# A change to a kernel

A Trainium2 kernel in raw Bass. Each change is traced through the code before it is run; then its result is given, and at the end why.

## The inputs

The reference program's inputs, by name, type and shape:

~~~text
L0_attn_x: float32 [16, 256, 128]
L0_attn_phazor_init_re: float32 [128]
L0_attn_phazor_init_im: float32 [128]
L0_attn_phazor_angle: float32 [128]
L0_attn_ln_minus_ln_phazor_abs: float32 [128]
L0_attn_last_conv_re: float32 [128]
L0_attn_last_conv_im: float32 [128]
L0_attn_ln_phazor_scale: float32 [128]
L0_ffn_router: float32 [128, 8]
L0_ffn_experts_gate: float32 [8, 128, 64]
L0_ffn_experts_up: float32 [8, 128, 64]
L0_ffn_experts_down: float32 [8, 64, 128]
L0_ffn_shared_gate: float32 [128, 128]
L0_ffn_shared_up: float32 [128, 128]
L0_ffn_shared_down: float32 [128, 128]
L1_attn_gamma: float32 [128]
L1_attn_w_q: float32 [128, 1024]
L1_attn_w_kv: float32 [128, 2048]
L1_attn_null_kv: float32 [16, 4, 64]
L1_attn_q_scale: float32 [64]
L1_attn_k_scale: float32 [64]
L1_attn_w_out: float32 [1024, 128]
L1_ffn_router_w: float32 [128, 4]
L1_ffn_router_b: float32 [4]
L1_ffn_load_balancer: float32 [4]
L1_ffn_sw_w1: float32 [128, 512]
L1_ffn_sw_w3: float32 [128, 512]
L1_ffn_sw_w2: float32 [512, 128]
L1_ffn_me_eq_w: float32 [128, 128]
L1_ffn_me_eq_b: float32 [128]
L1_ffn_me_wv: float32 [128, 128]
L1_ffn_me_bv: float32 [128]
L1_ffn_me_wo: float32 [128, 128]
L1_ffn_me_bo: float32 [128]
L1_ffn_me_c1w: float32 [128, 256]
L1_ffn_me_c1b: float32 [256]
L1_ffn_me_c2w: float32 [256, 128]
L1_ffn_me_c2b: float32 [128]
L1_ffn_ce_syn_w: float32 [128, 128]
L1_ffn_ce_syn_b: float32 [128]
L1_ffn_ce_wv: float32 [128, 128]
L1_ffn_ce_bv: float32 [128]
L1_ffn_ce_wo: float32 [128, 128]
L1_ffn_ce_bo: float32 [128]
L1_ffn_ce_n1g: float32 [128]
L1_ffn_ce_n1b: float32 [128]
L1_ffn_ce_f1w: float32 [128, 256]
L1_ffn_ce_f1b: float32 [256]
L1_ffn_ce_f2w: float32 [256, 128]
L1_ffn_ce_f2b: float32 [128]
L1_ffn_ce_n2g: float32 [128]
L1_ffn_ce_n2b: float32 [128]
L1_ffn_ce_gen_w: float32 [128, 128]
L1_ffn_ce_gen_b: float32 [128]
L1_ffn_ml_w1: float32 [128, 512]
L1_ffn_ml_b1: float32 [512]
L1_ffn_ml_w2: float32 [512, 128]
L1_ffn_ml_b2: float32 [128]
~~~

## The kernel

This version passes the check below. Parts that the changes do not touch are left out, as marked.

~~~python
from contextlib import ExitStack
import numpy as np
from concourse import mybir
F32 = mybir.dt.float32
F32R = mybir.dt.float32r
I32 = mybir.dt.int32
U32 = mybir.dt.uint32
ALU = mybir.AluOpType
ACT = mybir.ActivationFunctionType
AX_X = mybir.AxisListType.X
P = 128
EPS = 1e-5
TWO_PI = 6.283185307179586
# ... lines 14 to 23 left out
a_mix.9 l_u.3 a_scores.6 a_mix.10 l_hg.3 l_hu.3 a_oT.4 l_c.3 a_mix.11 l_g.4 a_scores.7 a_mix.12 l_hg.4 l_hc.3
a_mix.13 l_u.4 l_hu.4 a_oT.5 a_mix.14 l_down.0 a_mix.15 l_down.1 a_oT.6 a_oT.7 a_oT.8 l_dstats l_end l_down.2 l_astats l_down.3
# ... lines 26 to 35 stand in the diff
    def __init__(self, sem, per):
        self.sem, self.per = sem, per
    def at(self, g, n=None):
        return g * self.per + (self.per if n is None else n)
class Norm:
    def __init__(self, sb, signal, name, more=0, twice=False):
# ... lines 42 to 45 left out
        self.steps = signal(name + "_steps", 13 + more)
        self.rooted = signal(name + "_rooted", 1)
        self.scale, self.add = (1.0 + EPS, EPS * EPS) if twice else (1.0, EPS)
def program(nc, a, out):
    x = a["L0_attn_x"]
    B, L, D = x.shape
    SEQ = 2
    G = B // SEQ
    T = SEQ * L // P
    N = T * P
    H, DH, NULLS = 16, 64, 2
    E0 = a["L0_ffn_router"].shape[1]
    HID0 = a["L0_ffn_experts_gate"].shape[2] * E0
    J0 = HID0 // P
    I1 = a["L1_ffn_sw_w1"].shape[1]
    J1 = I1 // P
    E1 = a["L1_ffn_router_w"].shape[1]
    assert D == P and L == 2 * P and T == 4 and N == 512 and E0 == 8 and G >= 4
    start = 2.0 ** (-2.0 ** (-1.0))
    SLOPES = [start * start ** i for i in range(H)]
    MID = P // 2 - 1
    STEEP = 2
    LOW = 32
    with ExitStack() as ctx:
        def sb(name, shape, dt=F32):
            return ctx.enter_context(nc.sbuf_tensor(name, shape, dt))
        def sem(name):
            return ctx.enter_context(nc.semaphore(name))
        def signal(name, per):
            return Signal(sem(name), per)
        bank = [ctx.enter_context(nc.psum_tensor(f"bank{i}", [P, 512], F32)) for i in range(8)]
# ... lines 77 to 83 left out
        ident = sb("ident", [P, P])
        causal = sb("causal", [P, P])
# ... lines 86 to 92 stand in the diff
        conv_b = sb("conv_b", [P, L])
        conv_c = sb("conv_c", [P, L])
        decay_row = sb("decay_row", [P, N])
        vec = sb("vec", [P, 40])
        slope = sb("slope", [P, H])
        bias_k0 = sb("bias_k0", [P, H])
        bias_k0b = sb("bias_k0b", [P, STEEP])
        bias_k1 = sb("bias_k1", [P, H])
        bias_null = sb("bias_null", [P, T, H, NULLS])
        qk_scale = sb("qk_scale", [P, 1])
        w0_router = split_weight("w0_router", E0)
        w0_gate = split_weight("w0_gate", HID0 + P)
        w0_up = split_weight("w0_up", HID0 + P)
        w0_down = sb("w0_down", [P, J0 + 1, P])
        w_q = split_weight("w_q", H * DH)
        w_kv = split_weight("w_kv", 2 * H * DH)
        w_out = sb("w_out", [P, H * DH // P, P])
        w_nk = split_weight("w_nk", H * NULLS)
        w_nv = sb("w_nv", [H * NULLS, P])
        w1_router = sb("w1_router", [P, 8])
        b1_router = sb("b1_router", [P, 8])
        w_sw1 = sb("w_sw1", [P, I1])
        w_sw3 = sb("w_sw3", [P, I1])
        w_sw2 = sb("w_sw2", [P, J1, P])
        w_me = sb("w_me", [P, 2 * P])
        w_c2 = sb("w_c2", [P, 2, P])
        w_ce = sb("w_ce", [P, P])
        w_f1 = sb("w_f1", [P, 2 * P])
        w_f2 = sb("w_f2", [P, 2, P])
        w_gen = sb("w_gen", [P, P])
# ... lines 123 to 129 left out
        row_res = sb("row_res", [P, P])
        row_out = sb("row_out", [P, E1, P])
        xin = sb("xin", [P, T, D])
# ... lines 133 to 156 left out
        coef0 = sb("coef0", [LOW + E0, N], F32R)
# ... lines 158 to 164 left out
        val_flat = sb("val", [P, T * H * (DH + 1) + P - DH - 1])
        val = val_flat[:, 0:T * H * (DH + 1)].rearrange("p (t h d) -> p t h d", t=T, h=H)
# ... lines 167 to 171 left out
        mixed = sb("mixed", [P, T, H * DH])
# ... lines 173 to 198 left out
        col = {n: vec[:, i:i + 1] for i, n in enumerate(vlist)}
        c1b = vec[:, 26:28]
        f1b = vec[:, 28:30]
        nk_rows = mixed[0:32, 0, 0:64]
        nv_rows = mixed[0:32, 0, 64:128]
        qs_row = mixed[0:32, 0, 128:192]
# ... lines 205 to 207 left out
        nv_z = mixed[0:32, 0, 448:576]
        par_i = sb("par_i", [32, 2], I32)
        par = mixed[0:32, 0, 576:578]
        nk_ss = mixed[0:32, 0, 578:580]
        nk_zT = mixed[:, 0, 640:672]
        nv_zT = mixed[:, 0, 672:704]
        nv_pad = mixed[:, 1, 0:256].rearrange("p (c r) -> p c r", c=8)
        me_raw = [mixed[:, 2, 128 * i:128 * i + 128] for i in range(3)]
        me_c1 = mixed[:, 2, 384:640]
        me_p1 = mixed[:, 2, 640:896]
        me_p2 = mixed[:, 3, 0:256]
        ce_raw = [mixed[:, 3, 256 + 128 * i:384 + 128 * i] for i in range(3)]
        ce_v2 = mixed[:, 3, 640:768]
        time = kT[:, 0, 0:L + 1]
# ... lines 222 to 224 left out
        rpow = kT[:, 4, 0:L + 1]
        part_a = kT[:, 5, 0:L + 1]
        part_b = kT[:, 6, 0:L + 1]
        wT = [kT[:, 7, 128 * i:128 * i + 128] for i in range(4)] + [qT[:, 7, 128 * i:128 * i + 128] for i in range(3)]
        wqT = qT[:, 0:2, :].rearrange("p a (c n) -> p (a c) n", n=P)
        colb = [qT[:, 2, 128 * i:128 * i + 128] for i in range(3)]
        row_tmp = [qT[:, 3, 128 * i:128 * i + 128] for i in range(4)]
        lb_row = qT[:, 4, 0:8]
        w0_gate_raw = unit_flat[:, 0:HID0 + P]
        w0_up_raw = unit_flat[:, HID0 + P:2 * (HID0 + P)]
        w0_router_raw = unit_flat[:, 2 * (HID0 + P):2 * (HID0 + P) + E0]
        w_q_raw = unit_flat[:, 5 * N:5 * N + H * DH]
# ... lines 237 to 242 stand in the diff
        loaded3 = sem("loaded3")
        made = sem("made")
        pool_made = sem("pool_made")
# ... lines 246 to 254 stand in the diff
        all_set = sem("all_set")
        dve_passed = sem("dve_passed")
        pool_passed = sem("pool_passed")
        x_loaded = signal("x_loaded", 16)
        stored = signal("stored", 16)
        n_x = Norm(sb, signal, "n_x")
        n_y = Norm(sb, signal, "n_y", more=1)
# ... lines 262 to 276 left out
        def use(kind, t=0, k=0):
            return ring.index((kind, t, k))
        l_turned = signal("l_turned", 3)
        l_conv = signal("l_conv", 6)
# ... lines 281 to 283 left out
        l_pick = signal("l_pick", 10 + 2 * T)
        l_coefd = signal("l_coefd", 1)
        l_exp = signal("l_exp", 1)
        l_g = signal("l_g", J0 + 1)
        l_u = signal("l_u", J0 + 1)
        l_c = signal("l_c", J0)
        l_tanh = signal("l_tanh", J0 + 1)
        l_hg = signal("l_hg", J0 + 1)
        l_hu = signal("l_hu", J0 + 1)
        l_hc = signal("l_hc", J0)
        l_down = signal("l_down", T)
# ... lines 295 to 337 left out
        f_e = signal("f_e", T)
        f_bias = signal("f_bias", 5)
# ... lines 340 to 347 stand in the diff
            for name, *rest in S:
                if name.lower() in steps:
# ... lines 350 to 362 left out
        def first(g):
            return known(g) and g == 0
        xv = x.rearrange("(g s) (b p) d -> g p (s b) d", s=SEQ, p=P)
        ov = out.rearrange("(g s) (b p) d -> g p (s b) d", s=SEQ, p=P)
        column = lambda v: v.rearrange("(p a) -> p a", a=1)
# ... lines 368 to 431 stand in the diff
                load_x(i + 2)
                store(i - 1)
# ... lines 434 to 436 left out
            sp.wait_ge(stored.sem, stored.at(G))
        @block.gpsimd
        def _(pool):
            n = [0]
# ... lines 441 to 491 stand in the diff
                                       conv[:, 2 + k, :].rearrange("p (s t) -> p s t", s=SEQ),
                                       w[:].unsqueeze(1).to_broadcast([P, SEQ, L]), ALU.mult).then_inc(l_gain.sem, 1)
            def keep_x2(g):
                if not first(g):
                    pool.wait_ge(n_o.steps.sem, n_o.steps.at(g - 1))
                pool.wait_ge(n_d.steps.sem, n_d.steps.at(g))
                pool.sem_inc(pool_passed, 1)
# ... lines 499 to 516 left out
            def weigh_biases(g):
# ... lines 518 to 522 left out
                for e in range(1, E1):
                    if e == E1 - 1:
                        pool.wait_ge(f_bias.sem, f_bias.at(g, e))
                    pool.tensor_tensor(terms[e - 1], row_out[:, e, :].unsqueeze(1).to_broadcast([P, T, D]),
                                       pick1[:, 0, :, e:e + 1].to_broadcast([P, T, D]), ALU.mult).then_inc(f_bias.sem, 1)
                    if e > 1:
# ... lines 529 to 535 stand in the diff
                "f_bias": weigh_biases, "f_end_stats": root(n_f),
            })
        @block.scalar
        def _(act):
            n = [0]
# ... lines 541 to 558 stand in the diff
                made_by(act.activation(nv_zT, bank[0][:, 32:64], ACT.Copy))
                for i in range(2):
                    made_by(act.activation(wT[4 + i], bank[0][:, 128 * (i + 1):128 * (i + 2)], ACT.Copy))
                for k in range(2):
                    act.wait_ge(pe_made, k + 2)
                    made_by(act.activation(wqT[:, 4 * k:4 * k + 4, :], bank[1 + k][:].rearrange("p (c n) -> p c n", n=P), ACT.Copy))
                act.wait_ge(pe_made, 4)
                for i in range(3):
                    made_by(act.activation(wT[i], bank[7][:, 128 * i:128 * i + 128], ACT.Copy))
            def s_fold1():
                act.wait_ge(pe_made, 6)
                made_by(act.activation(me_p1, bank[1][:, 0:256], ACT.Copy))
            def s_fold2():
                act.wait_ge(pe_made, 7)
                made_by(act.activation(me_p2, bank[1][:, 256:512], ACT.Copy))
            def s_fold3():
# ... lines 575 to 666 left out
            def f_ce_apply(g):
                act.wait_ge(f_ce.sem, f_ce.at(g, 2))
                act.activation(ce_T, bank[6][:], ACT.Copy).then_inc(f_cec.sem, 1)
# ... lines 670 to 672 left out
            def f_ce2_apply(g):
# ... lines 674 to 679 stand in the diff
                "a_scores": score_exps, "a_ot": out_cols,
# ... lines 681 to 684 left out
        def _(dve):
            n = [0]
            def link(i):
                n[0] += 1
                i.then_inc(made, 1)
                dve.wait_ge(made, n[0])
            def split(w, full):
                link(V.tensor_copy(w.hi, full))
                link(V.tensor_tensor(w.lo, full, w.hi.bitcast(F32), ALU.subtract))
            V = nc.vector
            def s_phase():
                dve.wait_ge(act_made, 1)
                link(V.tensor_tensor(col["z"], col["decay"], col["scale"], ALU.mult))
# ... lines 698 to 704 stand in the diff
                    link(V.tensor_scalar(turns, frac, ROUND, None, ALU.add))
# ... lines 706 to 715 stand in the diff
                link(V.tensor_scalar(conv_a[:], part_a[:, 0:L], col["gate"], None, ALU.mult))
# ... lines 717 to 804 stand in the diff
                for t in range(T):
                    V.bn_stats(norm.six[:, t, :], tile(t)).then_inc(s.sem, 1)
                dve.wait_ge(s.sem, s.at(g, 4))
                dve.sem_inc(dve_passed, 1)
# ... lines 809 to 811 left out
                V.tensor_scalar(norm.var[:], norm.mv[:, :, 1], norm.scale, norm.add, ALU.mult, ALU.add).then_inc(s.sem, 1)
            def apply(norm, g, dst, tile):
                dve.wait_ge(norm.rooted.sem, norm.rooted.at(g))
                for t in range(T):
                    V.tensor_scalar(dst[:, t, :], tile(t), norm.mv[:, t, 0:1], norm.rstd[:, t:t + 1],
                                    ALU.subtract, ALU.mult).then_inc(norm.steps.sem, 1)
            def add_residual(norm, g, dst, normed, res):
# ... lines 819 to 829 stand in the diff
                                    bank[7][:].rearrange("p (s t) -> p s t", s=SEQ),
                                    w[:, 0:L].unsqueeze(1).to_broadcast([P, SEQ, L]), ALU.mult).then_inc(l_conv.sem, 1)
                for k in range(2):
                    dve.wait_ge(l_conv.sem, l_conv.at(g, 1 + k))
                    V.tensor_tensor_scan(conv[:, 2 + k, :], decay_row[:], conv[:, k, :], 0.0, ALU.mult, ALU.add).then_inc(l_conv.sem, 1)
            def e_sum(g):
# ... lines 836 to 841 left out
            def l_turn2(g):
                dve.wait_ge(l_turned.sem, l_turned.at(g, 2))
                stats(n_y, g, lambda t: bank[3][:, t * P:(t + 1) * P])
            def l_res(g):
# ... lines 846 to 1038 left out
            def f_end(g):
                apply(n_f, g, x4m, lambda t: x4m[:, t, :])
# ... lines 1041 to 1048 stand in the diff
                "a_null": a_null, "a_ss": a_sums, "a_u": a_units,
                "a_nexp": a_nexp_, "a_mix": a_mixes, "a_o": a_out_, "a_end": a_end,
# ... lines 1051 to 1055 left out
        def _(pe):
            mm = nc.tensor.matmul
            def mm3(dst, left, right):
                mm(dst, left.hi, right.hi, start=True, stop=False)
                mm(dst, left.hi, right.lo, start=False, stop=False)
                return mm(dst, left.lo, right.hi, start=False, stop=True)
            def turn(dst, src):
# ... lines 1063 to 1080 stand in the diff
            def s_fold1():
                pe.wait_ge(act_made, 14)
                mm(bank[7][:, 3 * P:], wT[5], ce_raw[2], start=True, stop=True).then_inc(pe_made, 1)
                mm(bank[1][:, 0:2 * P], wT[2], me_c1, start=True, stop=True).then_inc(pe_made, 1)
            def s_fold2():
                pe.wait_ge(act_made, 15)
                mm(bank[1][:, 2 * P:], wT[1], me_p1, start=True, stop=True).then_inc(pe_made, 1)
            def s_fold3():
                pe.wait_ge(act_made, 16)
                mm(bank[2][:, 0:2 * P], wT[0], me_p2, start=True, stop=True).then_inc(pe_made, 1)
# ... lines 1091 to 1096 stand in the diff
                mm(bank[0][:, 2 * P:3 * P], colb[2], w_gen[:], start=True, stop=True)
                for j in range(2):
# ... lines 1099 to 1109 left out
            def s_split():
                pe.wait_ge(all_set, 1)
            def e_turn1(g):
# ... lines 1113 to 1365 left out
~~~

## The check

Each version is built for the chip and then run in the instruction-level simulator with its race detector on. The run must end, and the outputs must be finite and agree with the reference within bounds. A version can fail by a data race, a semaphore race, a deadlock, NaN or inf, wrong values, a read of memory that it has not written, or a refusal by the build. The simulator fills memory that was never written with NaN and refuses most reads of bytes that still belong to an earlier tile.

## Change 1, to the kernel above

~~~diff
--- before.py
+++ after.py
@@ -26,10 +26,10 @@
 l_aapply a_o a_out l_x l_xl a_end
 """
 PROLOGUE = """
-e_stats s_phase e_apply s_conv e_turn1 e_scan s_w0 e_sum l_turn2 s_alibi l_res s_scale s_raw s_turn l_norm
-l_turn3 l_route l_pick l_exp l_coef l_cT s_fold1 l_g.0 s_pad s_fold2 l_hg.0 s_v2 l_u.0 s_fold3 l_c.0 s_fold4
-l_hu.0 l_g.1 l_g.2 l_hc.0 l_hg.1 s_bias l_u.1 l_c.1 l_hu.1 l_hc.1 E_stats l_c.2 l_hg.2 l_u.2 l_hu.2 l_hg.3 l_g.3
-l_u.3 E_apply l_hc.2 s_split l_c.3 l_hu.3 l_g.4 l_hc.3 l_hg.4 l_u.4 l_hu.4 E_turn1 E_scan l_down.0 l_down.1
+s_phase e_stats s_decay e_apply e_turn1 e_scan s_sel s_conv s_last e_sum s_w0 l_turn2 s_slopes s_fill s_alibi s_scale s_colb s_raw l_res l_norm
+l_turn3 l_route s_turn l_pick l_exp l_coef l_cT s_fold1 l_g.0 s_pad s_fold2 l_hg.0 s_v2 l_u.0 s_fold3 l_c.0 s_fold4
+l_hu.0 l_g.1 l_g.2 l_hc.0 l_hg.1 s_kvlo s_bias l_u.1 l_c.1 l_hu.1 l_hc.1 E_stats l_c.2 l_hg.2 l_u.2 l_hu.2 l_hg.3 l_g.3
+l_u.3 s_qlo E_apply l_hc.2 s_split l_c.3 l_hu.3 l_g.4 l_hc.3 l_hg.4 l_u.4 l_hu.4 E_turn1 E_scan l_down.0 l_down.1
 l_down.2 l_down.3 l_dstats l_end l_astats E_sum l_aapply l_xl l_x
 """
 class Signal:
@@ -86,7 +86,6 @@
         expert_no = sb("expert_no", [P, 4, 8])
         minus_half = sb("minus_half", [P, 16])
         sel = sb("sel", [LOW + E0, HID0], F32R)
-        part_no = sb("part_no", [P, 1])
         cos_t = sb("cos_t", [P, L + 1])
         sin_t = sb("sin_t", [P, L + 1])
         conv_a = sb("conv_a", [P, L])
@@ -237,6 +236,7 @@
         w_kv_raw = square[:].rearrange("p k n -> p (k n)")
         sel_f = qT[0:LOW + E0, 5, :]
         zraw = sb("zraw", [P, 4])
+        x0_loaded = sem("x0_loaded")
         loaded0 = sem("loaded0")
         loaded1 = sem("loaded1")
         loaded2 = sem("loaded2")
@@ -246,9 +246,18 @@
         act_made = sem("act_made")
         pe_made = sem("pe_made")
         z_made = sem("z_made")
+        conv_set = sem("conv_set")
         phase_made = sem("phase_made")
+        w0_rounded = sem("w0_rounded")
+        w0_rest = sem("w0_rest")
         w0_made = sem("w0_made")
+        alibi_made = sem("alibi_made")
+        wq_scaled = sem("wq_scaled")
+        qkv_rounded = sem("qkv_rounded")
+        f_scaled = sem("f_scaled")
+        colb_made = sem("colb_made")
         nk_summed = sem("nk_summed")
+        nk_rooted = sem("nk_rooted")
         raw_made = sem("raw_made")
         pad_made = sem("pad_made")
         v2_made = sem("v2_made")
@@ -340,8 +349,10 @@
         f_eb = signal("f_eb", E1 * T)
         def rows3(ap):
             return ap.rearrange("p (t d) -> p t d", t=T)
-        LOADS2, LOADS3 = 25, 25
-        POOL_MADE = 10 + H + 5 + 6
+        POOL_TIME, POOL_IDENT = 1, 4
+        POOL_SEL = POOL_IDENT + 7
+        POOL_SLOPE = POOL_SEL + 6 + H
+        POOL_FILLED = POOL_SLOPE + 8
         ACT_MADE = 17
         block = ctx.enter_context(nc.Block())
         def play(steps, S, **group):
@@ -368,64 +379,60 @@
         columns = lambda v: v.rearrange("(c p) -> p c", p=P)
         row = lambda v, n=P: v.partition_broadcast(n)
         nkv = a["L1_attn_null_kv"].rearrange("h (n two) d -> (h n) two d", two=2)
-        loads = [
+        loads2 = [
             (w_q_raw, a["L1_attn_w_q"]), (w_kv_raw, a["L1_attn_w_kv"]),
-            (w_out[:], a["L1_attn_w_out"].rearrange("(c p) d -> p c d", p=P)),
             (col["gamma"], column(a["L1_attn_gamma"])),
             (vec[0:64, 14:15], column(a["L1_attn_q_scale"])), (vec[64:128, 14:15], column(a["L1_attn_q_scale"])),
             (vec[0:64, 15:16], column(a["L1_attn_k_scale"])), (vec[64:128, 15:16], column(a["L1_attn_k_scale"])),
             (qs_row, row(a["L1_attn_q_scale"], 32)), (ks_row, row(a["L1_attn_k_scale"], 32)),
             (nk_rows, nkv[:, 0, :]), (nv_rows, nkv[:, 1, :]),
+            (ce_raw[0], a["L1_ffn_ce_syn_w"]), (ce_raw[1], a["L1_ffn_ce_wv"]), (ce_raw[2], a["L1_ffn_ce_wo"]),
+            (me_raw[0], a["L1_ffn_me_eq_w"]), (me_raw[1], a["L1_ffn_me_wv"]), (me_raw[2], a["L1_ffn_me_wo"]),
+            (me_c1, a["L1_ffn_me_c1w"]),
+            (col["eq_b"], column(a["L1_ffn_me_eq_b"])), (col["me_bv"], column(a["L1_ffn_me_bv"])),
+            (col["me_bo"], column(a["L1_ffn_me_bo"])),
+            (col["syn_b"], column(a["L1_ffn_ce_syn_b"])), (col["ce_bv"], column(a["L1_ffn_ce_bv"])),
+            (col["n1b"], column(a["L1_ffn_ce_n1b"])), (col["n2b"], column(a["L1_ffn_ce_n2b"])),
+            (w_f1[:], a["L1_ffn_ce_f1w"]), (w_gen[:], a["L1_ffn_ce_gen_w"]),
+            (w_out[:], a["L1_attn_w_out"].rearrange("(c p) d -> p c d", p=P)),
+        ]
+        loads3 = [
             (w1_router[:, 0:E1], a["L1_ffn_router_w"]),
             (b1_router[:, 0:E1], row(a["L1_ffn_router_b"])), (lb_row[:, 0:E1], row(a["L1_ffn_load_balancer"])),
-            (w_sw1[:], a["L1_ffn_sw_w1"]), (w_sw3[:], a["L1_ffn_sw_w3"]),
-            (w_sw2[:], a["L1_ffn_sw_w2"].rearrange("(c p) d -> p c d", p=P)),
-            (me_raw[0], a["L1_ffn_me_eq_w"]), (me_raw[1], a["L1_ffn_me_wv"]), (me_raw[2], a["L1_ffn_me_wo"]),
-            (me_c1, a["L1_ffn_me_c1w"]), (w_c2[:], a["L1_ffn_me_c2w"].rearrange("(c p) d -> p c d", p=P)),
-            (col["eq_b"], column(a["L1_ffn_me_eq_b"])), (col["me_bv"], column(a["L1_ffn_me_bv"])),
-            (col["me_bo"], column(a["L1_ffn_me_bo"])), (c1b, columns(a["L1_ffn_me_c1b"])),
-            (ce_raw[0], a["L1_ffn_ce_syn_w"]), (ce_raw[1], a["L1_ffn_ce_wv"]), (ce_raw[2], a["L1_ffn_ce_wo"]),
-            (col["syn_b"], column(a["L1_ffn_ce_syn_b"])), (col["ce_bv"], column(a["L1_ffn_ce_bv"])),
+            (c1b, columns(a["L1_ffn_me_c1b"])),
             (row_tmp[0], row(a["L1_ffn_ce_bo"])), (row_tmp[1], row(a["L1_ffn_ce_f2b"])),
             (row_tmp[2], row(a["L1_ffn_ce_gen_b"])), (row_tmp[3], row(a["L1_ffn_ce_n1b"])),
             (row_g1[:], row(a["L1_ffn_ce_n1g"])),
-            (col["n1g"], column(a["L1_ffn_ce_n1g"])), (col["n1b"], column(a["L1_ffn_ce_n1b"])),
-            (col["n2g"], column(a["L1_ffn_ce_n2g"])), (col["n2b"], column(a["L1_ffn_ce_n2b"])),
-            (w_f1[:], a["L1_ffn_ce_f1w"]), (w_f2[:], a["L1_ffn_ce_f2w"].rearrange("(c p) d -> p c d", p=P)),
-            (f1b, columns(a["L1_ffn_ce_f1b"])), (w_gen[:], a["L1_ffn_ce_gen_w"]),
+            (col["n1g"], column(a["L1_ffn_ce_n1g"])), (col["n2g"], column(a["L1_ffn_ce_n2g"])),
+            (f1b, columns(a["L1_ffn_ce_f1b"])),
+            (w_sw1[:], a["L1_ffn_sw_w1"]), (w_sw3[:], a["L1_ffn_sw_w3"]),
+            (w_sw2[:], a["L1_ffn_sw_w2"].rearrange("(c p) d -> p c d", p=P)),
+            (w_c2[:], a["L1_ffn_me_c2w"].rearrange("(c p) d -> p c d", p=P)),
+            (w_f2[:], a["L1_ffn_ce_f2w"].rearrange("(c p) d -> p c d", p=P)),
             (w_ml1[:], a["L1_ffn_ml_w1"]), (w_ml2[:], a["L1_ffn_ml_w2"].rearrange("(c p) d -> p c d", p=P)),
             (b_ml[:], columns(a["L1_ffn_ml_b1"])),
             (row_out[:, 1, :], row(a["L1_ffn_me_c2b"])), (row_out[:, 3, :], row(a["L1_ffn_ml_b2"])),
         ]
-        assert len(loads) == LOADS2 + LOADS3
+        LOADS2, LOADS3 = len(loads2), len(loads3)
         @block.sync
         def _(sp):
             def load_x(g):
-                if not first(g):
-                    sp.wait_ge(n_y.steps.sem, n_y.steps.at(g - 1))
+                sp.wait_ge(n_y.steps.sem, n_y.steps.at(g - 1))
                 sp.dma_start(xin[:], xv[g]).then_inc(x_loaded.sem, 16)
             def store(g):
                 sp.wait_ge(n_f.steps.sem, n_f.steps.at(g))
                 sp.dma_start(ov[g], x4[:]).then_inc(stored.sem, 16)
             sp.sem_inc(stored.sem, stored.per)
-            load_x(0)
-            for name, v in (("lnabs", "L0_attn_ln_minus_ln_phazor_abs"), ("angle", "L0_attn_phazor_angle"),
-                            ("scale", "L0_attn_ln_phazor_scale"), ("init_re", "L0_attn_phazor_init_re"),
+            sp.sem_inc(x_loaded.sem, x_loaded.per)
+            for name, v in (("lnabs", "L0_attn_ln_minus_ln_phazor_abs"), ("scale", "L0_attn_ln_phazor_scale"),
+                            ("angle", "L0_attn_phazor_angle"), ("init_re", "L0_attn_phazor_init_re"),
                             ("init_im", "L0_attn_phazor_init_im"), ("last_re", "L0_attn_last_conv_re"),
                             ("last_im", "L0_attn_last_conv_im")):
                 sp.dma_start(col[name], column(a[v])).then_inc(loaded0, 16)
-            for dst, src in (
-                (w0_router_raw, a["L0_ffn_router"]),
-                (w0_gate_raw[:, 0:HID0].rearrange("p (e d) -> p e d", e=E0), a["L0_ffn_experts_gate"].rearrange("e h d -> h e d")),
-                (w0_up_raw[:, 0:HID0].rearrange("p (e d) -> p e d", e=E0), a["L0_ffn_experts_up"].rearrange("e h d -> h e d")),
-                (w0_gate_raw[:, HID0:], a["L0_ffn_shared_gate"]),
-                (w0_up_raw[:, HID0:], a["L0_ffn_shared_up"]),
-                (w0_down[:, 0:J0, :], a["L0_ffn_experts_down"].rearrange("e d h -> (e d) h").rearrange("(j p) h -> p j h", p=P)),
-                (w0_down[:, J0, :], a["L0_ffn_shared_down"]),
-            ):
-                sp.dma_start(dst, src).then_inc(loaded1, 16)
-            for dst, src in loads[0::2]:
+            for dst, src in loads2:
                 sp.dma_start(dst, src, allow_slow_non_contiguous=True).then_inc(loaded2, 16)
+            for dst, src in loads3:
+                sp.dma_start(dst, src, allow_slow_non_contiguous=True).then_inc(loaded3, 16)
             load_x(1)
             load_x(2)
             for i in range(1, G - 2):
@@ -441,51 +448,65 @@
             def made_by(i):
                 n[0] += 1
                 i.then_inc(pool_made, 1)
+            made_by(pool.iota(time, pattern=[[1, L + 1]], base=0, channel_multiplier=0, allow_small_or_imprecise_dtypes=True))
             made_by(pool.memset(ident[:], 0.0))
-            made_by(pool.memset(causal[:], 1.0))
-            made_by(pool.memset(sel_f, 0.0))
-            pool.wait_ge(pool_made, n[0])
-            for r in range(2):
-                made_by(pool.memset(sel_f[LOW * r:LOW * r + E0, :], 1.0))
-                pool.wait_ge(pool_made, n[0])
-            made_by(pool.iota(time, pattern=[[1, L + 1]], base=0, channel_multiplier=0, allow_small_or_imprecise_dtypes=True))
-            made_by(pool.iota(expert_no[:].rearrange("p t e -> p (t e)"), pattern=[[0, T], [1, 8]], base=0, channel_multiplier=0, allow_small_or_imprecise_dtypes=True))
-            made_by(pool.iota(part_no[:], pattern=[[0, 1]], base=0, channel_multiplier=1, allow_small_or_imprecise_dtypes=True))
-            made_by(pool.iota(par_i[:], pattern=[[0, 2]], base=0, channel_multiplier=1))
             made_by(pool.memset(minus_half[:], -0.5))
-            for h in range(H):
-                made_by(pool.memset(slope[:, h:h + 1], SLOPES[h]))
-            made_by(pool.memset(val_flat[:], 1.0))
-            made_by(pool.memset(nv_pad, 0.0))
-            made_by(pool.memset(w1_router[:, E1:8], 0.0))
-            made_by(pool.memset(b1_router[:, E1:8], -1e30))
-            made_by(pool.memset(row_out[:, 0, :], 0.0))
             pool.wait_ge(pool_made, n[0])
             made_by(pool.affine_select(out=ident[:], in_=ident[:], compare_op=ALU.not_equal, fill=1.0, base=0,
                                        pattern=[[-1, P]], channel_multiplier=1))
-            made_by(pool.affine_select(out=causal[:], in_=causal[:], compare_op=ALU.is_ge, fill=0.0, base=0,
-                                       pattern=[[1, P]], channel_multiplier=-1))
-            for r in range(2):
-                sel_r = sel_f[LOW * r:LOW * r + E0, :]
-                made_by(pool.affine_select(out=sel_r, in_=sel_r, compare_op=ALU.is_ge, fill=0.0, base=0,
-                                           pattern=[[1, HID0]], channel_multiplier=-(HID0 // E0)))
+            assert n[0] == POOL_IDENT
+            def s_sel():
+                made_by(pool.memset(sel_f, 0.0))
+                for r in range(2):
+                    pool.wait_ge(pool_made, n[0])
+                    made_by(pool.memset(sel_f[LOW * r:LOW * r + E0, :], 1.0))
+                for r in range(2):
+                    sel_r = sel_f[LOW * r:LOW * r + E0, :]
+                    pool.wait_ge(pool_made, n[0])
+                    made_by(pool.affine_select(out=sel_r, in_=sel_r, compare_op=ALU.is_ge, fill=0.0, base=0,
+                                               pattern=[[1, HID0]], channel_multiplier=-(HID0 // E0)))
+                for r in range(2):
+                    sel_r = sel_f[LOW * r:LOW * r + E0, :]
+                    pool.wait_ge(pool_made, n[0])
+                    made_by(pool.affine_select(out=sel_r, in_=sel_r, compare_op=ALU.is_ge, fill=0.0, base=HID0 // E0 - 1,
+                                               pattern=[[-1, HID0]], channel_multiplier=HID0 // E0))
+                assert n[0] == POOL_SEL
+            def s_slopes():
+                made_by(pool.iota(expert_no[:].rearrange("p t e -> p (t e)"), pattern=[[0, T], [1, 8]], base=0, channel_multiplier=0, allow_small_or_imprecise_dtypes=True))
+                made_by(pool.iota(par_i[:], pattern=[[0, 2]], base=0, channel_multiplier=1))
+                for i, start in enumerate((-MID, -(MID + P), -(P - 1), 1)):
+                    made_by(pool.iota(zraw[:, i:i + 1], pattern=[[0, 1]], base=start, channel_multiplier=1, allow_small_or_imprecise_dtypes=True))
+                for h in range(H):
+                    made_by(pool.memset(slope[:, h:h + 1], SLOPES[h]))
+                assert n[0] == POOL_SLOPE
+            def s_fill():
+                made_by(pool.memset(causal[:], 1.0))
+                made_by(pool.memset(val[:, :, :, DH:DH + 1], 1.0))
+                made_by(pool.memset(val_flat[:, T * H * (DH + 1):], 1.0))
+                made_by(pool.memset(nv_pad, 0.0))
+                made_by(pool.memset(w1_router[:, E1:8], 0.0))
+                made_by(pool.memset(b1_router[:, E1:8], -1e30))
+                made_by(pool.memset(row_out[:, 0, :], 0.0))
                 pool.wait_ge(pool_made, n[0])
-            pool.wait_ge(pool_made, n[0])
-            for r in range(2):
-                sel_r = sel_f[LOW * r:LOW * r + E0, :]
-                made_by(pool.affine_select(out=sel_r, in_=sel_r, compare_op=ALU.is_ge, fill=0.0, base=HID0 // E0 - 1,
-                                           pattern=[[-1, HID0]], channel_multiplier=HID0 // E0))
+                made_by(pool.affine_select(out=causal[:], in_=causal[:], compare_op=ALU.is_ge, fill=0.0, base=0,
+                                           pattern=[[1, P]], channel_multiplier=-1))
+                assert n[0] == POOL_FILLED
                 pool.wait_ge(pool_made, n[0])
-            assert n[0] == POOL_MADE
+            def s_colb():
+                pool.wait_ge(loaded2, 16 * LOADS2)
+                for i, name in enumerate(("syn_b", "ce_bv", "n2b")):
+                    pool.tensor_copy(colb[i], col[name].to_broadcast([P, P])).then_inc(colb_made, 1)
             def null_norms():
                 pool.wait_ge(nk_summed, 1)
-                pool.tensor_tensor(nk_ss[:, 1:2], nk_ss[:, 0:1], minus_half[0:32, 0:1], ALU.pow).then_inc(pool_made, 1)
+                pool.tensor_tensor(nk_ss[:, 1:2], nk_ss[:, 0:1], minus_half[0:32, 0:1], ALU.pow).then_inc(nk_rooted, 1)
             def root(norm):
                 def step(g):
                     pool.wait_ge(norm.steps.sem, norm.steps.at(g, 9))
                     pool.tensor_tensor(norm.rstd[:], norm.var[:], minus_half[:, 0:4], ALU.pow).then_inc(norm.rooted.sem, 1)
                 return step
             def conv_gains(g):
+                if first(g):
+                    pool.wait_ge(conv_set, 1)
                 for k, w in enumerate((conv_a, conv_b)):
                     pool.wait_ge(l_conv.sem, l_conv.at(g, 3 + k))
                     pool.tensor_tensor(conv[:, k, :].rearrange("p (s t) -> p s t", s=SEQ),
@@ -529,7 +550,7 @@
                         pool.wait_ge(f_bias.sem, f_bias.at(g, 2 * e - 2))
                         pool.tensor_tensor(mix_bias, mix_bias, terms[e - 1], ALU.add).then_inc(f_bias.sem, 1)
             plan(pool, {
-                "s_scale": null_norms,
+                "s_sel": s_sel, "s_slopes": s_slopes, "s_fill": s_fill, "s_colb": s_colb, "s_scale": null_norms,
                 "e_stats": root(n_x), "e_scan": conv_gains, "l_turn2": root(n_y), "l_res": root(n_l), "l_dstats": root(n_d),
                 "l_astats": root(n_a), "a_keep": keep_x2, "a_ss": norms, "a_scores": mask, "a_o": root(n_o),
                 "f_stats": root(n_m), "f_ce": root(n_c), "f_ce_apply": ce_residual2, "f_ce2": root(n_c2),
@@ -541,18 +562,64 @@
             def made_by(i):
                 n[0] += 1
                 i.then_inc(act_made, 1)
-            act.wait_ge(loaded0, 16 * 7)
-            made_by(act.activation(col["decay"], col["lnabs"], ACT.Exp))
-            act.wait_ge(z_made, 1)
-            made_by(act.activation(col["r"], col["nz"], ACT.Exp))
-            act.wait_ge(pool_made, POOL_MADE)
-            made_by(act.activation(rpow, time, ACT.Exp, scale=col["nz"]))
-            assert n[0] == 3
-            act.wait_ge(phase_made, 1)
-            made_by(act.activation(sin_t[:], part_a, ACT.Sin, scale=TWO_PI))
-            made_by(act.activation(cos_t[:], part_b, ACT.Sin, scale=TWO_PI))
-            for dst, src in loads[1::2]:
-                act.dma_start(dst, src, allow_slow_non_contiguous=True).then_inc(loaded3, 16)
+            act.dma_start(xin[:], xv[0]).then_inc(x0_loaded, 16)
+            for dst, src in (
+                (w0_router_raw, a["L0_ffn_router"]),
+                (w0_gate_raw[:, 0:HID0].rearrange("p (e d) -> p e d", e=E0), a["L0_ffn_experts_gate"].rearrange("e h d -> h e d")),
+                (w0_gate_raw[:, HID0:], a["L0_ffn_shared_gate"]),
+                (w0_up_raw[:, 0:HID0].rearrange("p (e d) -> p e d", e=E0), a["L0_ffn_experts_up"].rearrange("e h d -> h e d")),
+                (w0_up_raw[:, HID0:], a["L0_ffn_shared_up"]),
+                (w0_down[:, 0:J0, :], a["L0_ffn_experts_down"].rearrange("e d h -> (e d) h").rearrange("(j p) h -> p j h", p=P)),
+                (w0_down[:, J0, :], a["L0_ffn_shared_down"]),
+            ):
+                act.dma_start(dst, src).then_inc(loaded1, 16)
+            def s_phase():
+                act.wait_ge(loaded0, 16 * 7)
+                made_by(act.activation(col["decay"], col["lnabs"], ACT.Exp))
+                act.wait_ge(z_made, 1)
+                made_by(act.activation(col["r"], col["nz"], ACT.Exp))
+                act.wait_ge(pool_made, POOL_TIME)
+                made_by(act.activation(rpow, time, ACT.Exp, scale=col["nz"]))
+                act.wait_ge(phase_made, 1)
+                made_by(act.activation(sin_t[:], part_a, ACT.Sin, scale=TWO_PI))
+                act.wait_ge(phase_made, 2)
+                made_by(act.activation(cos_t[:], part_b, ACT.Sin, scale=TWO_PI))
+                assert n[0] == 5
+            def s_w0():
+                act.wait_ge(loaded1, 16 * 7)
+                for w, full in ((w0_router, w0_router_raw), (w0_gate, w0_gate_raw), (w0_up, w0_up_raw)):
+                    act.activation(w.hi, full, ACT.Copy).then_inc(w0_rounded, 1)
+                act.activation(w0_down[:], w0_down[:], ACT.Copy, scale=0.5).then_inc(w0_rest, 1)
+                act.wait_ge(pool_made, POOL_SEL)
+                act.activation(sel[:], sel_f, ACT.Copy).then_inc(w0_rest, 1)
+                act.activation(coef0[:], sel_f, ACT.Copy, scale=0.0).then_inc(w0_rest, 1)
+            def s_alibi():
+                act.wait_ge(pool_made, POOL_SLOPE)
+                for dst, hs, i in ((bias_k0[:, 0:STEEP], slice(0, STEEP), 0), (bias_k0b[:], slice(0, STEEP), 1),
+                                   (bias_k1[:, 0:STEEP], slice(0, STEEP), 0), (bias_k0[:, STEEP:H], slice(STEEP, H), 2),
+                                   (bias_k1[:, STEEP:H], slice(STEEP, H), 3)):
+                    act.activation(dst, slope[:, hs], ACT.Copy, scale=zraw[:, i:i + 1]).then_inc(alibi_made, 1)
+                for k in range(NULLS):
+                    for b in range(2):
+                        act.activation(bias_null[:, b::2, 0:STEEP, k], slope[:, 0:STEEP].unsqueeze(1).to_broadcast([P, T // 2, STEEP]), ACT.Copy,
+                                       scale=float(k - NULLS - MID - P * b)).then_inc(alibi_made, 1)
+                    act.activation(bias_null[:, :, STEEP:H, k], slope[:, STEEP:H].unsqueeze(1).to_broadcast([P, T, H - STEEP]), ACT.Copy,
+                                   scale=float(k - NULLS - (P - 1))).then_inc(alibi_made, 1)
+            def s_scale():
+                act.wait_ge(loaded2, 16 * LOADS2)
+                act.activation(w_q_raw, w_q_raw, ACT.Copy, scale=col["gamma"]).then_inc(wq_scaled, 1)
+                act.activation(w_kv.hi, w_kv_raw, ACT.Copy, scale=col["gamma"]).then_inc(qkv_rounded, 1)
+                act.wait_ge(wq_scaled, 1)
+                act.activation(w_q.hi, w_q_raw, ACT.Copy).then_inc(qkv_rounded, 1)
+            def s_bias():
+                act.wait_ge(loaded3, 16 * LOADS3)
+                act.activation(w_sw2[:], w_sw2[:], ACT.Copy, scale=0.5).then_inc(f_scaled, 1)
+                act.wait_ge(pe_made, 9)
+                act.activation(w_f1[:], w_f1[:], ACT.Copy, scale=col["n1g"]).then_inc(f_scaled, 1)
+                act.activation(w_gen[:], w_gen[:], ACT.Copy, scale=col["n2g"]).then_inc(f_scaled, 1)
+                act.wait_ge(pool_made, POOL_FILLED)
+                act.wait_ge(alibi_made, 11)
+                act.wait_ge(w0_rest, 3)
             def s_turn():
                 act.wait_ge(pe_made, 1)
                 made_by(act.activation(nk_zT, bank[0][:, 0:32], ACT.Copy))
@@ -674,6 +741,7 @@
                 act.wait_ge(f_gT.sem, f_gT.at(g))
                 act.activation(ce_T, bank[6][:], ACT.Copy).then_inc(f_cec.sem, 1)
             plan(act, {
+                "s_phase": s_phase, "s_w0": s_w0, "s_alibi": s_alibi, "s_scale": s_scale, "s_bias": s_bias,
                 "s_turn": s_turn, "s_fold1": s_fold1, "s_fold2": s_fold2, "s_fold3": s_fold3,
                 "l_turn3": to_cols, "l_exp": exps0, "l_ct": coef_cols, "l_g": tanh_l,
                 "l_x": xa_cols, "a_m": projected, "a_t": flat, "a_v": values, "a_nexp": null_exps,
@@ -698,7 +766,7 @@
                 link(V.tensor_scalar(col["nz"], col["z"], -1.0, None, ALU.mult))
                 dve.sem_inc(z_made, 1)
                 link(V.tensor_tensor(col["theta"], col["angle"], col["scale"], ALU.mult))
-                dve.wait_ge(pool_made, POOL_MADE)
+                dve.wait_ge(pool_made, POOL_TIME)
                 link(V.tensor_scalar(phase, time, col["theta"], 1.0 / TWO_PI, ALU.mult, ALU.mult))
                 for shift, dst in ((0.0, part_a), (0.25, part_b)):
                     link(V.tensor_scalar(frac, phase, shift, None, ALU.add))
@@ -706,10 +774,16 @@
                     link(V.tensor_scalar(turns, turns, -ROUND, None, ALU.add))
                     link(V.tensor_tensor(frac, frac, turns, ALU.subtract))
                     link(V.tensor_scalar(dst, frac, 0.4999999, -0.4999999, ALU.min, ALU.max))
-                dve.sem_inc(phase_made, 1)
+                    dve.sem_inc(phase_made, 1)
+            def s_decay():
+                dve.wait_ge(act_made, 2)
+                dve.wait_ge(pool_made, POOL_TIME)
+                dr = decay_row[:].rearrange("p (s t) -> p s t", s=SEQ)
+                link(V.tensor_scalar(dr, time[:, 0:L].unsqueeze(1).to_broadcast([P, SEQ, L]), 0.0, col["r"], ALU.mult, ALU.add))
+                link(V.memset(dr[:, :, 0:1], 0.0))
+                link(V.tensor_scalar(col["gate"], col["r"], -1.0, 1.0, ALU.mult, ALU.add))
             def s_conv():
                 dve.wait_ge(act_made, 5)
-                link(V.tensor_scalar(col["gate"], col["r"], -1.0, 1.0, ALU.mult, ALU.add))
                 c0, s0 = cos_t[:, 0:L], sin_t[:, 0:L]
                 link(V.tensor_scalar(part_a[:, 0:L], s0, col["init_im"], None, ALU.mult))
                 link(V.scalar_tensor_tensor(out=part_a[:, 0:L], in0=c0, scalar=col["init_re"], in1=part_a[:, 0:L], op0=ALU.mult, op1=ALU.subtract))
@@ -717,88 +791,72 @@
                 link(V.tensor_scalar(part_b[:, 0:L], c0, col["init_im"], None, ALU.mult))
                 link(V.scalar_tensor_tensor(out=part_b[:, 0:L], in0=s0, scalar=col["init_re"], in1=part_b[:, 0:L], op0=ALU.mult, op1=ALU.add))
                 link(V.tensor_scalar(conv_b[:], part_b[:, 0:L], col["gate"], None, ALU.mult))
+                dve.sem_inc(conv_set, 1)
+            def s_last():
                 c1, s1 = cos_t[:, 1:L + 1], sin_t[:, 1:L + 1]
                 link(V.tensor_scalar(part_a[:, 0:L], s1, col["last_im"], None, ALU.mult))
                 link(V.scalar_tensor_tensor(out=part_a[:, 0:L], in0=c1, scalar=col["last_re"], in1=part_a[:, 0:L], op0=ALU.mult, op1=ALU.subtract))
                 link(V.tensor_tensor(part_a[:, 0:L], part_a[:, 0:L], rpow[:, 1:L + 1], ALU.mult))
                 link(V.tensor_scalar(conv_c[:], part_a[:, 0:L], col["gate"], None, ALU.mult))
-                dr = decay_row[:].rearrange("p (s t) -> p s t", s=SEQ)
-                link(V.tensor_scalar(dr, time[:, 0:L].unsqueeze(1).to_broadcast([P, SEQ, L]), 0.0, col["r"], ALU.mult, ALU.add))
-                link(V.memset(dr[:, :, 0:1], 0.0))
-            def s_alibi():
-                link(V.tensor_scalar(zraw[:, 0:1], part_no[:], -float(MID), None, ALU.add))
-                link(V.tensor_scalar(zraw[:, 1:2], part_no[:], -float(MID + P), None, ALU.add))
-                link(V.tensor_scalar(zraw[:, 2:3], part_no[:], -float(P - 1), None, ALU.add))
-                link(V.tensor_scalar(zraw[:, 3:4], part_no[:], 1.0, None, ALU.add))
-                link(V.tensor_scalar(bias_k0[:, 0:STEEP], slope[:, 0:STEEP], zraw[:, 0:1], None, ALU.mult))
-                link(V.tensor_scalar(bias_k0b[:], slope[:, 0:STEEP], zraw[:, 1:2], None, ALU.mult))
-                link(V.tensor_scalar(bias_k1[:, 0:STEEP], slope[:, 0:STEEP], zraw[:, 0:1], None, ALU.mult))
-                link(V.tensor_scalar(bias_k0[:, STEEP:H], slope[:, STEEP:H], zraw[:, 2:3], None, ALU.mult))
-                link(V.tensor_scalar(bias_k1[:, STEEP:H], slope[:, STEEP:H], zraw[:, 3:4], None, ALU.mult))
-                for t in range(T):
-                    for k in range(NULLS):
-                        link(V.tensor_scalar(bias_null[:, t, 0:STEEP, k], slope[:, 0:STEEP], float(k - NULLS - MID - P * (t % 2)), None, ALU.mult))
-                        link(V.tensor_scalar(bias_null[:, t, STEEP:H, k], slope[:, STEEP:H], float(k - NULLS - (P - 1)), None, ALU.mult))
             def s_w0():
-                dve.wait_ge(loaded1, 16 * 7)
-                link(V.tensor_scalar(w0_down[:], w0_down[:], 0.5, None, ALU.mult))
-                for w, full in ((w0_router, w0_router_raw), (w0_gate, w0_gate_raw), (w0_up, w0_up_raw)):
-                    split(w, full)
-                link(V.tensor_copy(sel[:], sel_f))
-                link(V.tensor_scalar(coef0[:], sel_f, 0.0, None, ALU.mult))
+                for k, (w, full) in enumerate(((w0_router, w0_router_raw), (w0_gate, w0_gate_raw), (w0_up, w0_up_raw))):
+                    dve.wait_ge(w0_rounded, k + 1)
+                    link(V.tensor_tensor(w.lo, full, w.hi.bitcast(F32), ALU.subtract))
+                dve.wait_ge(w0_rest, 3)
                 dve.sem_inc(w0_made, 1)
             def s_scale():
                 dve.wait_ge(loaded2, 16 * LOADS2)
-                dve.wait_ge(loaded3, 16 * LOADS3)
-                link(V.tensor_scalar(w_sw2[:], w_sw2[:], 0.5, None, ALU.mult))
-                link(V.tensor_scalar(w_q_raw, w_q_raw, col["gamma"], None, ALU.mult))
-                link(V.tensor_scalar(w_kv_raw, w_kv_raw, col["gamma"], None, ALU.mult))
                 link(V.tensor_tensor(qk_scale[:], col["qs"], col["ks"], ALU.mult))
-                link(V.tensor_tensor(b1_router[:, 0:E1], b1_router[:, 0:E1], lb_row[:, 0:E1], ALU.add))
                 link(V.tensor_tensor(qs_row, qs_row, ks_row, ALU.mult))
                 link(V.tensor_tensor(nk_sq, nk_rows, nk_rows, ALU.mult))
                 link(V.tensor_reduce(nk_ss[:, 0:1], nk_sq, AX_X, ALU.add))
                 link(V.tensor_scalar(nk_ss[:, 0:1], nk_ss[:, 0:1], 1e-24, None, ALU.max))
                 dve.sem_inc(nk_summed, 1)
             def s_raw():
+                dve.wait_ge(pool_made, POOL_SLOPE)
                 link(V.tensor_scalar(par_i[:], par_i[:], 1, 1, ALU.logical_shift_right, ALU.bitwise_and))
                 link(V.tensor_copy(par[:, 1:2], par_i[:, 0:1]))
                 link(V.tensor_scalar(par[:, 0:1], par[:, 1:2], -1.0, 1.0, ALU.mult, ALU.add))
-                dve.wait_ge(pool_made, POOL_MADE + 1)
-                link(V.tensor_scalar(nk_rows, nk_rows, nk_ss[:, 1:2], None, ALU.mult))
-                link(V.tensor_tensor(nk_rows, nk_rows, qs_row, ALU.mult))
+                for s in range(2):
+                    link(V.tensor_scalar(nv_z[:, 64 * s:64 * s + 64], nv_rows, par[:, s:s + 1], None, ALU.mult))
+                dve.wait_ge(nk_rooted, 1)
+                link(V.scalar_tensor_tensor(out=nk_rows, in0=nk_rows, scalar=nk_ss[:, 1:2], in1=qs_row, op0=ALU.mult, op1=ALU.mult))
                 for s in range(2):
                     link(V.tensor_scalar(nk_z[:, 64 * s:64 * s + 64], nk_rows, par[:, s:s + 1], None, ALU.mult))
-                    link(V.tensor_scalar(nv_z[:, 64 * s:64 * s + 64], nv_rows, par[:, s:s + 1], None, ALU.mult))
-                link(V.tensor_copy(colb[0], col["syn_b"].to_broadcast([P, P])))
-                link(V.tensor_copy(colb[1], col["ce_bv"].to_broadcast([P, P])))
-                link(V.tensor_copy(colb[2], col["n2b"].to_broadcast([P, P])))
                 dve.sem_inc(raw_made, 1)
             def s_pad():
                 dve.wait_ge(act_made, 7)
-                for c in range(8):
-                    link(V.tensor_copy(nv_pad[:, c, 4 * c:4 * c + 4], nv_zT[:, 4 * c:4 * c + 4]))
+                dve.wait_ge(pool_made, POOL_FILLED)
+                link(V.tensor_copy(mixed[:, 1, 0:288].rearrange("p (c r) -> p c r", c=8)[:, :, 0:4],
+                                   nv_zT.rearrange("p (c r) -> p c r", c=8)))
                 dve.sem_inc(pad_made, 1)
             def s_v2():
                 dve.wait_ge(pe_made, 5)
                 link(V.tensor_tensor(ce_v2, bank[7][:, 384:512], ident[:], ALU.add))
                 dve.sem_inc(v2_made, 1)
             def s_bias():
+                dve.wait_ge(loaded3, 16 * LOADS3)
+                dve.wait_ge(pool_made, POOL_FILLED)
+                link(V.tensor_tensor(b1_router[:, 0:E1], b1_router[:, 0:E1], lb_row[:, 0:E1], ALU.add))
+                link(V.tensor_tensor(row_res[:], row_tmp[1], row_tmp[3], ALU.add))
                 dve.wait_ge(pe_made, 9)
                 link(V.tensor_copy(w_ce[:], bank[0][:, 0:P]))
                 link(V.tensor_tensor(row_ce[:], bank[0][:, P:2 * P], row_tmp[0], ALU.add))
                 link(V.tensor_tensor(row_out[:, 2, :], bank[0][:, 2 * P:3 * P], row_tmp[2], ALU.add))
-                link(V.tensor_tensor(row_res[:], row_tmp[1], row_tmp[3], ALU.add))
                 link(V.tensor_tensor(b_me[:], bank[7][:, 0:2], c1b, ALU.add))
                 link(V.tensor_tensor(b_f1[:], bank[7][:, 2:4], f1b, ALU.add))
                 split(w_nk, bank[7][:, 8:8 + H * NULLS])
                 link(V.tensor_copy(w_nv[:], bank[7][0:H * NULLS, 128:128 + P]))
-                link(V.tensor_scalar(w_f1[:], w_f1[:], col["n1g"], None, ALU.mult))
-                link(V.tensor_scalar(w_gen[:], w_gen[:], col["n2g"], None, ALU.mult))
+            def s_kvlo():
+                dve.wait_ge(qkv_rounded, 1)
+                link(V.scalar_tensor_tensor(out=w_kv.lo, in0=w_kv_raw, scalar=col["gamma"], in1=w_kv.hi.bitcast(F32), op0=ALU.mult, op1=ALU.subtract))
+            def s_qlo():
+                dve.wait_ge(qkv_rounded, 2)
+                link(V.tensor_tensor(w_q.lo, w_q_raw, w_q.hi.bitcast(F32), ALU.subtract))
             def s_split():
                 dve.wait_ge(act_made, ACT_MADE)
-                for w, full in ((w_q, w_q_raw), (w_kv, w_kv_raw)):
-                    split(w, full)
+                dve.wait_ge(f_scaled, 3)
+                dve.wait_ge(alibi_made, 11)
                 dve.sem_inc(all_set, 1)
             def stats(norm, g, tile):
                 s = norm.steps
@@ -819,11 +877,16 @@
                 dve.wait_ge(norm.steps.sem, norm.steps.at(g, 13))
                 V.tensor_tensor(dst[:], normed[:], res[:], ALU.add).then_inc(norm.steps.sem, 1)
             def e_stats(g):
-                dve.wait_ge(x_loaded.sem, x_loaded.at(g))
+                if first(g):
+                    dve.wait_ge(x0_loaded, 16)
+                else:
+                    dve.wait_ge(x_loaded.sem, x_loaded.at(g))
                 stats(n_x, g, lambda t: xin[:, t, :])
             def e_apply(g):
                 apply(n_x, g, xn, lambda t: xin[:, t, :])
             def e_scan(g):
+                if first(g):
+                    dve.wait_ge(act_made, 5)
                 dve.wait_ge(l_turned.sem, l_turned.at(g, 1))
                 for k, w in enumerate((cos_t, sin_t)):
                     V.tensor_tensor(conv[:, k, :].rearrange("p (s t) -> p s t", s=SEQ),
@@ -1041,8 +1104,8 @@
                 dve.wait_ge(stored.sem, stored.at(g))
                 add_residual(n_f, g, x4, x4m, x3)
             plan(dve, {
-                "s_phase": s_phase, "s_conv": s_conv, "s_alibi": s_alibi, "s_w0": s_w0, "s_scale": s_scale, "s_raw": s_raw,
-                "s_pad": s_pad, "s_v2": s_v2, "s_bias": s_bias, "s_split": s_split,
+                "s_phase": s_phase, "s_decay": s_decay, "s_conv": s_conv, "s_last": s_last, "s_w0": s_w0, "s_scale": s_scale, "s_raw": s_raw,
+                "s_pad": s_pad, "s_kvlo": s_kvlo, "s_qlo": s_qlo, "s_v2": s_v2, "s_bias": s_bias, "s_split": s_split,
                 "e_stats": e_stats, "e_apply": e_apply, "e_scan": e_scan, "e_sum": e_sum, "l_turn2": l_turn2, "l_res": l_res,
                 "l_norm": l_norm, "l_turn3": l_turn3, "l_ct": l_cT, "l_xl": l_xl, "l_route": l_route, "l_pick": l_pick_, "l_coef": l_coef, "l_hg": l_hg_, "l_hu": l_hu_,
                 "l_hc": l_hc_, "l_dstats": l_down_, "l_end": l_end, "l_astats": a_stats, "l_aapply": a_apply,
@@ -1063,18 +1126,22 @@
                 for t in range(4):
                     last = nc.tensor.transpose(dst[:, t * P:(t + 1) * P], src(t), ident[:])
                 return last
-            pe.wait_ge(pool_made, POOL_MADE)
+            pe.wait_ge(pool_made, POOL_IDENT)
             def s_w0():
                 pe.wait_ge(w0_made, 1)
+                pe.wait_ge(w0_rest, 3)
             def s_turn():
                 pe.wait_ge(raw_made, 1)
+                pe.wait_ge(loaded2, 16 * LOADS2)
                 nc.tensor.transpose(bank[0][:, 0:32], nk_z, ident[0:32, 0:32])
                 nc.tensor.transpose(bank[0][:, 32:64], nv_z, ident[0:32, 0:32])
                 for i in range(2):
                     last = nc.tensor.transpose(bank[0][:, (i + 1) * P:(i + 2) * P], ce_raw[i], ident[:])
                 last.then_inc(pe_made, 1)
+                pe.wait_ge(wq_scaled, 1)
                 for k in range(2):
                     turn(bank[1 + k], lambda t: w_q_raw[:, (4 * k + t) * P:(4 * k + t + 1) * P]).then_inc(pe_made, 1)
+                pe.wait_ge(l_conv.sem, l_conv.at(0, 2))
                 for i in range(3):
                     last = nc.tensor.transpose(bank[7][:, i * P:(i + 1) * P], me_raw[i], ident[:])
                 last.then_inc(pe_made, 1)
@@ -1091,6 +1158,7 @@
             def s_fold4():
                 pe.wait_ge(v2_made, 1)
                 pe.wait_ge(pad_made, 1)
+                pe.wait_ge(colb_made, 3)
                 mm(bank[0][:, 0:P], wT[4], ce_v2, start=True, stop=True)
                 mm(bank[0][:, P:2 * P], colb[0], ce_v2, start=True, stop=False)
                 mm(bank[0][:, P:2 * P], colb[1], ce_raw[2], start=False, stop=True)
~~~

### Trace

1. Inventory, in diff order.
- PROLOGUE: new steps `s_decay s_sel s_last s_slopes s_fill s_colb s_kvlo s_qlo`; `e_apply e_turn1 e_scan` before `s_conv`; `s_turn` after `l_turn3 l_route`.
- `part_no` removed; eleven semaphores added.
- `LOADS2/3` become list lengths; `POOL_MADE` splits into 1, 4, SEL, SLOPE, FILLED.
- Loads split into `loads2`/`loads3`, both on SP; x(0) and layer-0 weights go to ACT's queue.
- Pool setup becomes steps; `val` is filled only in its ones column and tail; `colb` moves to Pool.
- ACT takes roundings, alibi biases and scalings (`w0_rest`, `alibi_made`, `wq_scaled`, `qkv_rounded`, `f_scaled`).
- DVE: `s_decay`, `s_last`, a fused `nk_rows`, a single-copy `s_pad`, `s_kvlo`, `s_qlo`, new waits.
- PE: start wait POOL_IDENT; waits on `w0_rest`, `loaded2`, `wq_scaled`, `l_conv`, `colb_made`.

2. Pool counts. Start: iota 1, ident 2, minus_half 3, affine 4; `assert n[0] == POOL_IDENT` holds. `s_sel`: 1+2+2+2 = 7, giving 11. `s_slopes`: 2 iotas + 4 zraw + 16 = 22, giving 33. `s_fill`: 7 memsets + 1 select = 8, giving 41. Each overlapping rewrite is preceded by `pool.wait_ge(pool_made, n[0])`. Only Pool increments this semaphore now, because `null_norms` moved to `nk_rooted`.

3. Load counts. `loads2`: 2+1+4+2+2+3+3+1+3+4+2+1 = 28. `loads3`: 3+1+4+1+2+1+2+1+1+1+2+1+2 = 22. The sum of 50 equals the old total. Readers: `s_colb` takes syn_b, ce_bv and n2b, all in loads2. Folding matrices, me_c1, w_f1, w_gen and w_out are in loads2, which PE awaits in `s_turn`. row_tmp, c1b, f1b, n1g, n2g and w_sw2 are in loads3, awaited in both `s_bias` steps. Remaining loads3 weights reach PE through DVE's wait and then `all_set`.

4. x(0). `sp.sem_inc(x_loaded.sem, x_loaded.per)` gives 16; `load_x(1)` makes 32 = at(1). Group 0 waits `x0_loaded` 16, a different semaphore with one DMA in flight. `load_x(1)` waits `n_y.steps.at(0)`, which follows group 0's reads as before.

5. Phase. DVE waits `act_made` 1, posts z_made, waits POOL_TIME 1, and each loop turn posts `phase_made`: 1 after part_a, 2 after part_b. ACT reads each after its value. Could DVE rewrite part_a while Sin reads it? `s_conv` waits act_made 5, and ACT is strict FIFO by the Trainium skill's PSUM page. `s_decay` reads `r` after act_made 2 and time after 1. Closed.

6. Convolution cycle? Pool `e_scan` waits conv_set, posted by DVE `s_conv`, which follows DVE `e_scan`. DVE `e_scan` waits act_made 5 and `l_turned`, and its printed scans wait only l_conv 1 and 2, both its own. Then `s_conv` needs nothing from Pool, so Pool proceeds, and `e_sum` comes later. conv_a and conv_b finish under `link` before the increment; `s_last` precedes `e_sum`. No cycle.

7. Selector. ACT `s_w0` waits POOL_SEL = 11; Pool's `s_sel` comes before `l_turn2` in its queue, so PE's `w0_rest` 3 does not depend on Pool's later steps. w0_rest counts w0_down, sel, coef0 = 3. DVE's lo parts follow w0_rounded 1, 2, 3; w0_made follows. sel_f has all 40 rows written by the first memset, so coef0 gets zeros.

8. Alibi. zraw bases -63, -191, -127, 1 equal the former additions. Five products plus 2 × (2+1) = 11 increments, matching both waits of 11. For b=1, `b::2` is t=1,3 with factor k-2-63-128, the old value. Shapes [P,2,2] and [P,4,14] match their inputs. A [P,1] scale is legal for ACTIVATE by the Trainium skill's ScalarE page.

9. Q and KV. `w_q_raw` is scaled in place (wq_scaled 1); `w_kv.hi` is rounded from raw × gamma (qkv_rounded 1); ACT waits wq_scaled before `w_q.hi` (2). `s_kvlo` computes raw × gamma - hi; `s_qlo` waits 2. PE transposes w_q_raw only after wq_scaled. No printed line reads a scaled w_kv_raw.

10. Null rows. `s_raw` waits POOL_SLOPE for par_i, then nk_rooted for nk_ss[:,1]. The fused operation equals the two old ones. `s_pad`: old offset 32c+4c = 36c; new stride 288/8 = 36, width 4, last end 252+4 = 256. Same bytes, after POOL_FILLED. This DVE order also puts POOL_SLOPE before `l_pick`, covering expert_no.

11. Partial fill of `val`. Could a 128-wide read past head 15 of tile t meet unwritten bytes? The tail of 63 is filled and ones columns are set; columns 0:64 of each head come from `values`. The read spills into tile t+1, so all of `values` must precede the mixes. Those lines are left out; `a_v` is a step separate from `a_mix`. No printed failure.

12. `s_turn` now follows `l_turn3 l_route` on PE. It writes banks 0, 1, 2, 7. Bank 7's printed reader is DVE `e_scan`, covered by `l_conv.at(0, 2)` and also by raw_made, posted later on DVE. l_turn2's bank is 3. The banks of l_turn3 and l_route are left out, so a logits read in banks 0-2 or 7 cannot be excluded or shown.

13. Deadlock over the later order. Pool: l_turn2, s_slopes, s_fill, null_norms, s_colb, then n_l. DVE: s_scale posts nk_summed before s_raw waits nk_rooted, then l_res. PE s_turn waits raw_made, loaded2, wq_scaled, all earlier in their queues. Fold4 waits colb_made 3, also earlier. pe_made: s_turn 4, fold1 6, fold2 7, fold3 8, fold4 9; ACT and DVE `s_bias` wait 9 after fold4. act_made: 5+2+2+2+3 = 14, as fold1 expects. ACT scales w_f1 and w_gen only after pe_made 9; `s_split` waits f_scaled 3. Every wait has an earlier producer.

14. Weighing. Counts, values and orders agree wherever printed. The riskiest new accesses are the bank writes of the moved `s_turn`, closed for bank 7 by `pe.wait_ge(l_conv.sem, l_conv.at(0, 2))` and open only in unseen lines for the rest, then the thinner `val` fill. A pass is the forecast, with a data race as the main alternative.

Verdict before the run: it passes the check (chance of passing: 75 in 100).

### Result

The version passed the check. It also gave the right result on a Trainium2 chip.

## Why change 1 passed

A near version failed with a data race:

~~~text
PsumBankConflict: PSUM bank conflict (core 0): DVE READ(bank0) and the earlier Activation READ(bank0) both use PSUM bank 0, partitions 0-31, and nothing orders them: the earlier instruction is Activation instruction #53 and engine DVE is only synchronized with Activation instructions through #50.
Prior Instruction I-1145 : ACT Activation wait:S[pe_made]>=9 out=[dt.float32@w_ce_set:[[128, 128], [1, 128]]] in=[dt.float32@bank0_set:[[512, 128], [1, 128]], 0, 1, 0] func=ActivationFunctionType.Copy  update:S[f_scaled]++1
[cut]
~~~

From that version to this one:

~~~diff
--- before.py
+++ after.py
@@ -616,5 +616,4 @@
                 act.activation(w_sw2[:], w_sw2[:], ACT.Copy, scale=0.5).then_inc(f_scaled, 1)
                 act.wait_ge(pe_made, 9)
-                act.activation(w_ce[:], bank[0][:, 0:P], ACT.Copy).then_inc(f_scaled, 1)
                 act.activation(w_f1[:], w_f1[:], ACT.Copy, scale=col["n1g"]).then_inc(f_scaled, 1)
                 act.activation(w_gen[:], w_gen[:], ACT.Copy, scale=col["n2g"]).then_inc(f_scaled, 1)
@@ -842,4 +841,5 @@
                 link(V.tensor_tensor(row_res[:], row_tmp[1], row_tmp[3], ALU.add))
                 dve.wait_ge(pe_made, 9)
+                link(V.tensor_copy(w_ce[:], bank[0][:, 0:P]))
                 link(V.tensor_tensor(row_ce[:], bank[0][:, P:2 * P], row_tmp[0], ALU.add))
                 link(V.tensor_tensor(row_out[:, 2, :], bank[0][:, 2 * P:3 * P], row_tmp[2], ALU.add))
@@ -856,5 +856,5 @@
             def s_split():
                 dve.wait_ge(act_made, ACT_MADE)
-                dve.wait_ge(f_scaled, 4)
+                dve.wait_ge(f_scaled, 3)
                 dve.wait_ge(alibi_made, 11)
                 dve.sem_inc(all_set, 1)
~~~

The easiest break is bank 0 in the new two-engine `s_bias`. After `pe.wait` chains reach `pe_made` 9, ACT and DVE both start, and nothing orders them against each other. In the near version ACT ran `act.activation(w_ce[:], bank[0][:, 0:P], ACT.Copy)`, while DVE read columns P to 3P of the same bank for `row_ce` and `row_out`. The message names the ACT copy (I-1145, Activation #53, wait `pe_made`>=9) against a DVE READ of bank 0. The DVE instruction is not named; it is likely the `row_ce` add. DVE was synchronized with ACT only through #50.

The Trainium skill's PSUM page gives the rule: two engines may not access one bank and 32-partition quadrant at once, read against read and disjoint columns included. The shared `pe_made` wait orders each after PE, not after the other.

Here `link(V.tensor_copy(w_ce[:], bank[0][:, 0:P]))` keeps every bank-0 read of `s_bias` on DVE; ACT's `s_bias` touches only SBUF. ACT's earlier bank-0 copies in `s_turn` finish before `act_made` 14, which PE awaits in `s_fold1`, ahead of `s_fold4` and so of DVE's `pe_made` 9. `f_scaled` is 3 because ACT makes three scalings. The near version on a chip: not run.

The trace in hindsight. Step 13 came nearest, with the `pe_made` 9 and `act_made` 14 chains, but it tested them for deadlock and never asked which PSUM banks ACT and DVE share inside `s_bias`; that risk was missed.

Step 1 is false: "eleven semaphores added". The diff adds ten: `x0_loaded`, `conv_set`, `w0_rounded`, `w0_rest`, `alibi_made`, `wq_scaled`, `qkv_rounded`, `f_scaled`, `colb_made`, `nk_rooted`.

Step 2 gives a false reason: "Only Pool increments this semaphore now, because `null_norms` moved to `nk_rooted`." `null_norms` is a Pool step, so its old increment of `pool_made` came from Pool as well. The move takes that increment off `pool_made`; `null_norms` comes after `s_fill` on Pool, so the counts 1, 4, 11, 33 and 41 would hold either way.

The other counts recount correctly: 28 and 22 loads, 11, 33 and 41 for Pool, 11 alibi increments.

Steps 11 and 12 rested on left-out lines (`values`, the mixes, the banks of `l_turn3` and `l_route`). The pass shows no violation there in the simulator; the ordering lines remain unprinted.

To carry over. When setup work is divided between ScalarE and VectorE, list the PSUM bank of every operand on each side: two engines released by the same TensorE count are not ordered with each other, and even two reads of one bank and quadrant conflict.
